# Three-layer relational graph convolution with residual and layer normalization

A Trainium2 kernel in raw Bass, and a series of changes to it. Each change is traced through the code, then its result is given.

Edges are cut into 832 tiles of 128, handled in 208 groups of four. Pool, the sync queue and the act queue gather source rows from DRAM into the 26 group slots of `ring`; DVE builds weighted one-hot matrices, PE multiplies them with the rows, and act's `evacuate` copies the sums out of PSUM. PE then applies the relation weights, and DVE adds the results to windows of `out_t`; the loop repeats for `count_of` passes per layer. After the first two layers the rows are written to `table` for the next gather, and the last layer adds the residual and normalizes each row. Semaphores order all engines and DMAs: `gathered` and the row semaphores release PE, while `a_full`, `ring_free`, `sync_slot_free` and `sync_pass_open` release slots for refilling.

## The inputs

The reference program's inputs, by name, type and shape:

~~~text
x: float32 [6250, 128]
src: int32 [106250]
dst: int32 [106250]
edge_type_8: int32 [106250]
L0_gnn_Ws: float32 [3, 8, 128, 128]
L0_gnn_W_roots: float32 [3, 128, 128]
L0_gnn_bs: float32 [3, 128]
~~~

## The kernel

This version passes the check below. Parts that the changes do not touch are left out, as marked.

~~~python
from contextlib import ExitStack
import concourse.bass as bass
from concourse import mybir
F32 = mybir.dt.float32
BF16 = mybir.dt.bfloat16
I32 = mybir.dt.int32
ALU = mybir.AluOpType
ACT = mybir.ActivationFunctionType
AX = mybir.AxisListType
N = 6250
E = 106250
D = 128
R = 8
L = 3
P = 128
EPS = 1e-5
RAW = -(-E // (P * P))
FULL = E // (P * P)
TAIL = (E - FULL * P * P) // P
REST = E - FULL * P * P - TAIL * P
CT = 16
GT = 4
G = 26
LOOKS = [0, 4, 8, 13, 17, 21, 26]
AHEAD = G // 2
PAIR = 2 * GT
NU = -(-E // (P * CT))
UNITS = 4
NU += -NU % UNITS
NT = NU * CT
assert NT % (G * GT) == 0
NQ = NT // GT
FREES = G // 2
LOADS = 8
SYNC_TILES = 15
ACT_TILES = (8, 11)
WIN = 16
KEYS = R * WIN
BN = 8
CELLS = BN * R
BUCKETS = -(-N // BN)
NEAR = WIN // BN + 1
BWIN = 32
PARTS = 3
NO_TYPE = 2000
BLK = 512
NB = -(-N // BLK)
NS = -(-N // P)
TB = BLK // P
BANKS = 6
PER = NU // UNITS // NB
NTAIL = N - (NS - 1) * P
NPAD = N + WIN
GROUPS = [-AHEAD + lo - LOOKS[3] for lo in LOOKS[3:-1]]
GROUPS += [q for n in range(NQ // G + 1) for q in (n * G + lo for lo in LOOKS[:-1])]
STARTS = [q + AHEAD for q in GROUPS if q + AHEAD < NQ]
def spread(first, last, n):
    return [first + (last - first) * k // max(n - 1, 1) for k in range(n)]
def owners(kind):
    sync = {q * GT + GT - 1: "sync" for q in spread(2, NQ - G, SYNC_TILES)}
    act = {q * GT + GT - 2: "act" for q in spread(26, NQ - 8, ACT_TILES[kind])}
    return {**sync, **act}
OWNERS = [owners(kind) for kind in range(2)]
BPAD = BUCKETS + BWIN
def rgcn(nc, x, src, dst, typ, Ws, Wr, bs, out, table):
    with ExitStack() as ctx:
        def sb(name, shape, dt):
            return ctx.enter_context(nc.sbuf_tensor(name, shape, dt))
        def sem(name):
            return ctx.enter_context(nc.semaphore(name))
        def pair(name):
            return [sem(f"{name}{i}") for i in range(2)]
        ident = sb("ident", [P, P], F32)
        ident_bf = sb("ident_bf", [P, P], BF16)
        zeros = sb("zeros", [P, P], BF16)
        iota_1 = sb("iota_1", [P, P], F32)
        iota_bf = sb("iota_bf", [P, CELLS, CT], BF16)
        ones = sb("ones", [1, P], F32)
        eps = sb("eps", [P, 1], F32)
        low = sb("low", [P, RAW], F32)
        low_i = sb("low_i", [P, RAW], I32)
        low_bkt = sb("low_bkt", [P, RAW], I32)
        high = sb("high", [P, RAW], F32)
        span = sb("span", [P, RAW], F32)
        most_span = sb("most_span", [P, 1], F32)
        src_t = sb("src_t", [P, RAW * P], I32)
        rel_t = sb("rel_t", [P, RAW * P], F32)
        typ_t = sb("typ_t", [P, RAW * P], F32)
        cell_t = sb("cell_t", [P, RAW * P], BF16)
        brel_t = sb("brel_t", [P, RAW * P], F32)
        rel_k = sb("rel_k", [P, NT], F32)
        brel_k = sb("brel_k", [P, NT], F32)
        crel_bf = sb("crel_bf", [P, NT], BF16)
        key = sb("key", [P, NT], F32)
        weight = sb("weight", [P, NT], F32)
        crel_k = weight[:, 0:NT]
        over_f = key[0:1, :]
        count_k = sb("count_k", [1, UNITS + NU], I32)
        base_0 = sb("base_0", [1, NT], I32)
        base_k = sb("base_k", [1, NT], I32)
        bucket_0 = sb("bucket_0", [1, NT], I32)
        bucket_k = sb("bucket_k", [1, NT], I32)
        span_i = sb("span_i", [1, 6], I32)
        passes = sb("passes", [1, 4], I32)
        row_idx = sb("row_idx", [1, 2, P], I32)
        act_row_idx = sb("act_row_idx", [1, 2, P], I32)
        ring = sb("ring", [P, G, GT, D], F32)
        onehot = sb("onehot", [P, 2, GT, KEYS], F32)
        oh_cell = sb("oh_cell", [P, 2, CELLS, GT], BF16)
        oh_cell_t = sb("oh_cell_t", [CELLS, 2, GT * P], BF16)
        count_cell = sb("count_cell", [P, UNITS, CELLS, CT], BF16)
        count_bkt = sb("count_bkt", [P, UNITS, BWIN, CT], BF16)
        oh_bkt = sb("oh_bkt", [P, G * GT, NEAR], BF16)
        picked = sb("picked", [P, G * GT, NEAR, PARTS], F32)
        looked = sb("looked", [P, G * GT], F32)
        sums = sb("sums", [D, 2, R, PAIR, WIN], F32)
        inverse = sb("inverse", [CELLS, BPAD], F32)
        inv_rest = sb("inv_rest", [CELLS, BPAD], F32)
        inv_parts = sb("inv_parts", [CELLS, BPAD, PARTS], BF16)
        with ExitStack() as early:
            def sb_early(name, shape, dt):
                return early.enter_context(nc.sbuf_tensor(name, shape, dt))
            iota_i = sb_early("iota_i", [P, P], I32)
            raw_src = sb_early("raw_src", [P, RAW, P], I32)
            raw_dst = sb_early("raw_dst", [P, RAW, P], I32)
            raw_typ = sb_early("raw_typ", [P, RAW, P], I32)
            bkt_i = sb_early("bkt_i", [P, RAW, P], I32)
            node_i = raw_dst
        h_t = sb("h_t", [D, NB * BLK], F32)
        out_t = sb("out_t", [D, NS * P], F32)
        slots = ring[:, :, :, :].rearrange("p g t d -> p (g t) d")
        rows = slots[:, 0:NB * TB, :]
        h_tail = h_t[:, :].rearrange("p (t d) -> p t d", d=D)[:, NB * TB - 3 * RAW:NB * TB, :]
        sums_flat = sums[:, :, :, :, :].rearrange("p b r t w -> p (b r t w)")
        f_src, f_dst, f_bkt = (h_tail[:, n * RAW:(n + 1) * RAW, :] for n in range(3))
        f_typ, f_cell = (sums_flat[:, n * RAW * P:(n + 1) * RAW * P].rearrange("p (t d) -> p t d", d=P)
                         for n in range(2))
        x_rows = out_t[:, :].rearrange("p (t d) -> p t d", d=D)
        x_again = h_t[:, 0:NS * P].rearrange("p (t d) -> p t d", d=D)
        w_rel = sb("w_rel", [D, R, D], F32)
        w_root = sb("w_root", [D, D], F32)
        bias = sb("bias", [D, 1], F32)
        stats = sb("stats", [P, NS, 6], F32)
        moments = sb("moments", [P, NB * TB, 2], F32)
        std = sb("std", [P, NB * TB], F32)
        rstd = sb("rstd", [P, NB * TB], F32)
        shift = sb("shift", [P, NB * TB], F32)
        ps_a = [ctx.enter_context(nc.psum_tensor(f"ps_a{i}", [P, BLK], F32)) for i in range(2)]
        ps_o = [ctx.enter_context(nc.psum_tensor(f"ps_o{i}", [P, BLK], F32)) for i in range(2)]
        ps_r = [ctx.enter_context(nc.psum_tensor(f"ps_r{i}", [P, BLK], F32)) for i in range(2)]
        ps_c = ps_a + ps_o
        ps_w = [ctx.enter_context(nc.psum_tensor(f"ps_w{i}", [P, BLK], F32)) for i in range(2)]
        dst_in = sem("dst_in")
        typ_in = sem("typ_in")
        src_in = sem("src_in")
        x_in = sem("x_in")
        w_in = sem("w_in")
        table_in = sem("table_in")
        out_in = sem("out_in")
        const_step = sem("const_step")
# ... lines 161 to 174 left out
        first_ready = sem("first_ready")
        unit_full = [sem(f"unit_full{u}") for u in range(UNITS)]
        unit_free = [sem(f"unit_free{u}") for u in range(UNITS)]
        counted = sem("counted")
        windows_free = sem("windows_free")
# ... lines 180 to 197 left out
        sync_pass_open = sem("sync_pass_open")
        sync_step = sem("sync_step")
        sync_idx_in = pair("sync_idx_in")
        sync_rows_in = pair("sync_rows_in")
        act_idx_in = pair("act_idx_in")
        act_rows_in = pair("act_rows_in")
        table_ready_act = sem("table_ready_act")
        gathered = [sem(f"gathered{q}") for q in range(G)]
# ... lines 206 to 226 left out
        def take(eng, credit):
            eng.wait_ge(credit, 1)
            eng.sem_inc(credit, -1)
        def load_value(eng, ap, lo, hi, why):
            _, v = nc.values_load_multi_w_load_instructions(
                ap, engines=[eng.engine], min_val=lo, max_val=hi, skip_runtime_bounds_check_because=why)
            return v
        def load_passes(eng):
            return load_value(eng, passes[0:1, 0:1], 1, BUCKETS + 1, "a span of nodes over the window")[0]
        def load_bases(eng, start, n):
            return load_value(eng, base_k[0:1, bass.ds(start, n)], 0, N, "the chip clamps them to N")
        def load_buckets(eng, start, n):
            return load_value(eng, bucket_k[0:1, bass.ds(start, n)], 0, BUCKETS,
                              "the chip clamps them to the number of buckets")
        def block_cols(n):
            return min(BLK, N - n * BLK)
        def tile_rows(n):
            return min(P, N - n * P)
        def blocks_of(n):
            return range(n * TB, min((n + 1) * TB, NS))
        banks = ps_r + ps_a + ps_o
        block = ctx.enter_context(nc.Block())
        @block.sync
        def _(sp):
            cut = FULL * P * P
            sp.wait_ge(raw_cleared, 3)
            for raw, flat, landed in ((raw_dst, dst, dst_in), (raw_src, src, src_in), (raw_typ, typ, typ_in)):
# ... lines 254 to 260 left out
                if raw is raw_dst:
                    sp.dma_start(raw[TAIL:TAIL + 1, FULL, REST:P],
                                 flat[E - (P - REST):E].rearrange("(p e) -> p e", p=1)).then_inc(landed, 16)
                    for tile in range(TAIL + 1, NT - FULL * P):
                        sp.dma_start(raw[tile:tile + 1, FULL, :],
                                     flat[E - P:E].rearrange("(p e) -> p e", p=1)).then_inc(landed, 16)
            whole = (NS - 1) * P
            sp.dma_start(x_rows[:, 0:NS - 1, :], x[0:whole, :].rearrange("(t p) d -> p t d", p=P))\
              .then_inc(x_in, 16)
            sp.dma_start(x_rows[0:NTAIL, NS - 1, :], x[whole:N, :]).then_inc(x_in, 16)
            def load_weights(layer, landed):
                sp.dma_start(w_rel[:, :, :], Ws[bass.ds(layer, 1), :, :, :].rearrange("l r k d -> k (l r) d"))\
                  .then_inc(w_in, 16)
                sp.dma_start(w_root[:, :], Wr[bass.ds(layer, 1), :, :].rearrange("l k d -> (l k) d"))\
                  .then_inc(w_in, 16)
                sp.dma_start(bias[:, :], bs[bass.ds(layer, 1), :].rearrange("l d -> d l"))\
                  .then_inc(w_in, 16)
                sp.wait_ge(w_in, landed)
                sp.sem_inc(w_ready, 1)
            idx_of = [sp.alloc_register(f"sync_idx_done{b}") for b in range(2)]
            rows_of = [sp.alloc_register(f"sync_rows_done{b}") for b in range(2)]
            for reg in idx_of + rows_of:
                sp.reg_mov(reg, 0)
            def row_numbers(tile, b):
                sp.reg_add(idx_of[b], idx_of[b], 16)
                sp.dma_start(row_idx[0:1, b, :], src[tile * P:(tile + 1) * P].rearrange("(o e) -> o e", o=1))\
                  .then_inc(sync_idx_in[b], 16)
            def gather_rows(source, kind):
                tiles = [i for i in range(NT) if OWNERS[kind].get(i) == "sync"]
                with sp.Fori(0, count_of):
                    take(sp, sync_pass_open)
                    row_numbers(tiles[0], 0)
                    for n, tile in enumerate(tiles):
                        b, q, t = n % 2, tile // GT % G, tile % GT
                        if n + 1 < len(tiles):
                            row_numbers(tiles[n + 1], (n + 1) % 2)
                        rows_before, idx_now = sp.snap(rows_of[b]), sp.snap(idx_of[b])
                        sp.reg_add(rows_of[b], rows_of[b], P * 16)
                        if n >= 2:
                            sp.wait_ge(sync_rows_in[b], rows_before)
                        sp.wait_ge(sync_idx_in[b], idx_now)
                        sp.sem_inc(sync_step, 1)
                        take(sp, sync_step)
                        if tile >= G * GT:
                            take(sp, sync_slot_free)
                        for e in range(0, P, LOADS):
                            node = load_value(sp, row_idx[0:1, b, e:e + LOADS], 0, N - 1,
                                              "the graph's edges join its nodes")
                            for j in range(LOADS):
                                sp.dma_start(ring[e + j:e + j + 1, q, t, :], source[bass.ds(node[j], 1), :])\
                                  .then_inc(sync_rows_in[b], 16)
                    rows_now = [sp.snap(reg) for reg in rows_of]
                    for b in range(2):
                        sp.wait_ge(sync_rows_in[b], rows_now[b])
                    sp.sem_inc(sync_step, 1)
                    take(sp, sync_step)
            load_weights(0, 48)
            take(sp, passes_ready[3])
            count_of = load_passes(sp)
            gather_rows(x, 0)
            with sp.Fori(1, L) as layer:
                for n in range(NB):
                    take(sp, rows_full[n % 2])
                    lo, cols = n * BLK, block_cols(n)
                    if cols == BLK:
                        sp.dma_start(table[lo:lo + BLK, :].rearrange("(t p) d -> p t d", p=P),
                                     rows[:, n * TB:(n + 1) * TB, :]).then_inc(table_in, 16)
                    else:
                        sp.dma_start(table[lo:N, :], rows[0:cols, n * TB, :]).then_inc(table_in, 16)
                sp.wait_ge(table_in, layer * (16 * NB))
                sp.sem_inc(table_ready, 1)
                sp.sem_inc(table_ready_act, 1)
                take(sp, w_used)
                load_weights(layer, layer * 48 + 48)
                gather_rows(table, 1)
            take(sp, h_free)
            sp.dma_start(x_again[:, 0:NS - 1, :], x[0:whole, :].rearrange("(t p) d -> p t d", p=P))\
              .then_inc(x_in, 16)
            sp.dma_start(x_again[0:NTAIL, NS - 1, :], x[whole:N, :]).then_inc(x_in, 16)
            for n in range(NB):
                take(sp, out_full)
                sp.sem_inc(block_free[n % BANKS], 1)
                lo, cols = n * BLK, block_cols(n)
                if cols == BLK:
                    sp.dma_start(out[lo:lo + BLK, :].rearrange("(t p) d -> p t d", p=P),
                                 rows[:, n * TB:(n + 1) * TB, :]).then_inc(out_in, 16)
                else:
                    sp.dma_start(out[lo:N, :], rows[0:cols, n * TB, :]).then_inc(out_in, 16)
            sp.wait_ge(out_in, 16 * NB)
        @block.gpsimd
        def _(pool):
# ... lines 352 to 357 left out
            nc.gpsimd.memset(ones[:, :], 1.0)
            nc.gpsimd.memset(inverse[:, :], 0.0)
            nc.gpsimd.memset(count_k[:, :], 0)
            nc.gpsimd.iota(iota_i[:, :], pattern=[[1, P]], base=0, channel_multiplier=0).then_inc(const_ready, 1)
# ... lines 362 to 378 left out
            take(pool, src_cols_ready)
            with pool.Fori(0, count_of):
                gather(x, 0)
            with pool.Fori(1, L):
                take(pool, table_ready)
                with pool.Fori(0, count_of):
                    gather(table, 1)
        @block.vector
        def _(dve):
            def done(ins):
                ins.then_inc(dve_step, 1)
                dve.wait_ge(dve_step, 1)
                dve.sem_inc(dve_step, -1)
            dve.wait_ge(const_ready, 3)
            nc.vector.tensor_scalar(iota_1[:, :], iota_i[:, :], 1.0, None, ALU.add)
            nc.vector.tensor_copy(iota_bf[:, :, :], iota_i[:, 0:CELLS].unsqueeze(2).broadcast_to([P, CELLS, CT]))
            nc.vector.tensor_copy(ident_bf[:, :], ident[:, :])
            dve.wait_ge(dst_in, 16 * (4 + NT - FULL * P - TAIL - 1))
            nc.vector.tensor_reduce(low_i[:, :], raw_dst[:, :, :], AX.X, ALU.min)
            done(nc.vector.tensor_reduce(high[:, :], raw_dst[:, :, :], AX.X, ALU.max))
            nc.vector.tensor_copy(low[:, :], low_i[:, :])
# ... lines 400 to 411 left out
            nc.vector.tensor_scalar(bkt_i[:, :, :], raw_dst[:, :, :], BN.bit_length() - 1, None,
                                    ALU.arith_shift_right)
            done(nc.vector.tensor_tensor(f_dst[:, :, :], raw_dst[:, :, :],
                                         low_i[:, :].unsqueeze(2).broadcast_to([P, RAW, P]), ALU.subtract))
            dve.sem_inc(rel_ready, 1)
            nc.vector.tensor_scalar(node_i[:, :, :], raw_dst[:, :, :], BN - 1, None, ALU.bitwise_and)
# ... lines 418 to 449 left out
            def cells(q):
                b = q % 2
                take(dve, cell_free[b])
                nc.vector.tensor_tensor(
                    oh_cell[:, b, :, :],
                    cell_t[:, q * GT:(q + 1) * GT].unsqueeze(1).broadcast_to([P, CELLS, GT]),
                    iota_bf[:, :, 0:GT], ALU.is_equal).then_inc(cell_full[b], 1)
            def load_units(entry, n):
                return load_value(dve, count_k[0:1, bass.ds(entry, n)], 0, BUCKETS,
                                  "the chip clamps them to the number of buckets")
            def add_counts(start, h):
                take(dve, unit_free[h])
                take(dve, counted)
                here = inverse[:, bass.ds(start, BWIN)]
                nc.vector.tensor_tensor(here, here, ps_c[h][0:CELLS, 0:BWIN], ALU.add).then_inc(counted, 1)
            take(dve, bkt_rows_ready)
            for b in range(2):
# ... lines 467 to 470 left out
            def first_windows():
                nc.vector.tensor_copy(base_k[:, :], base_0[:, :])
                done(nc.vector.tensor_copy(rel_k[:, :], rel_t[:, 0:NT]))
# ... lines 474 to 507 left out
            def next_windows(look):
                nc.vector.tensor_scalar(base_k[:, :], base_k[:, :], float(WIN), float(N), ALU.add, ALU.min)
                if look:
                    nc.vector.tensor_scalar(bucket_k[:, :], bucket_k[:, :], float(WIN // BN), float(BUCKETS),
                                            ALU.add, ALU.min)
                    nc.vector.tensor_scalar(brel_k[:, :], brel_k[:, :], float(WIN // BN), None, ALU.subtract)
                done(nc.vector.tensor_scalar(rel_k[:, :], rel_k[:, :], float(WIN), None, ALU.subtract))
            def which_bucket(lo, hi):
                tiles = (hi - lo) * GT
                nc.vector.tensor_tensor(
                    oh_bkt[:, 0:tiles, :],
                    brel_k[:, lo * GT:hi * GT].unsqueeze(2).broadcast_to([P, tiles, NEAR]),
                    iota_bf[:, 0:NEAR, 0].unsqueeze(1).broadcast_to([P, tiles, NEAR]), ALU.is_equal)\
                    .then_inc(weights_step, 1)
            def pick(r, tiles):
                take(dve, weights_full[r])
                take(dve, weights_step)
                nc.vector.tensor_tensor(
                    picked[:, 0:tiles, :, :],
                    ps_w[r][:, 0:tiles * NEAR * PARTS].rearrange("p (c w k) -> p c w k", w=NEAR, k=PARTS),
                    oh_bkt[:, 0:tiles, :].unsqueeze(3).broadcast_to([P, tiles, NEAR, PARTS]), ALU.mult)\
                    .then_inc(weights_step, 1)
            def add_parts(r, tiles):
                take(dve, weights_step)
                dve.sem_inc(weights_free[r], 1)
                nc.vector.tensor_reduce(looked[:, 0:tiles],
                                        picked[:, 0:tiles, :, :].rearrange("p c w k -> p c (w k)"),
                                        AX.X, ALU.add).then_inc(weights_step, 1)
            def keep_weights(lo, hi):
                take(dve, weights_step)
                here = weight[:, lo * GT:hi * GT]
                nc.vector.tensor_tensor(here, here, looked[:, 0:(hi - lo) * GT], ALU.max)\
                    .then_inc(weights_step, 1)
            def keys():
                done(nc.vector.tensor_tensor(key[:, :], typ_t[:, 0:NT], rel_k[:, :], ALU.add))
                done(nc.vector.scalar_tensor_tensor(key[:, :], rel_k[:, :], 0.0, key[:, :], ALU.is_ge, ALU.mult))
                done(nc.vector.scalar_tensor_tensor(key[:, :], rel_k[:, :], float(WIN), key[:, :],
                                                    ALU.is_lt, ALU.mult))
            def weigh(q, t):
                b, col = q % 2, q * GT + t
                ins = nc.vector.tensor_scalar(
                    onehot[:, b, t, :], iota_1[:, :], key[:, col:col + 1],
                    weight[:, col:col + 1], ALU.is_equal, ALU.mult)
                if t + 1 == GT:
                    ins.then_inc(oh_full[b], 1)
            def add_out(start, q, t):
                b, at = q // 2 % 2, (q % 2 * GT + t) * WIN
                here = out_t[:, bass.ds(start[t], WIN)]
                take(dve, added)
                nc.vector.tensor_tensor(here, here, ps_o[b][:, at:at + WIN], ALU.add).then_inc(added, 1)
# ... lines 558 to 590 left out
            def layer_sums(look):
                with dve.Fori(0, count_of):
                    if look:
                        dve.sem_inc(windows_full, 1)
                    keys()
                    if look:
                        lo, hi = STARTS[0], STARTS[1]
                        for q in range(AHEAD):
                            cells(q)
                            if q == hi + 1:
                                which_bucket(lo, hi)
                                pick(0, hi * GT)
                                add_parts(0, hi * GT)
                                keep_weights(lo, hi)
                                take(dve, weights_step)
                    take(dve, root_added)
                    for q in range(2):
                        take(dve, oh_free[q % 2])
                        for t in range(GT):
                            weigh(q, t)
                    for q in range(NQ + 2):
                        slot(q, look)
                    dve.wait_ge(added, 1)
                    for s in sums_ready:
                        dve.sem_inc(s, 1)
                    if look:
                        take(dve, windows_free)
                    next_windows(look)
            dve.sem_inc(added, 1)
            take(dve, first_ready)
            for layer in range(L - 1):
                layer_sums(layer == 0)
                for n in range(1, NB, 2):
                    take(dve, block_full[n % BANKS])
                    part, tiles = tile_rows(n * TB), len(blocks_of(n))
                    done(nc.vector.tensor_scalar(
                        rows[0:part, n * TB:n * TB + tiles, :],
                        banks[n % BANKS][0:part, 0:tiles * D].rearrange("p (t d) -> p t d", d=D),
                        0.0, None, ALU.max))
                    dve.sem_inc(rows_full[1], 1)
# ... lines 631 to 633 left out
            def tile_of(n, s):
                return banks[n % BANKS][0:tile_rows(s), (s - n * TB) * D:(s - n * TB + 1) * D]
            def take_stats(n):
                take(dve, block_full[n % BANKS])
                for s in blocks_of(n):
                    ins = nc.vector.bn_stats(stats[0:tile_rows(s), s, :], tile_of(n, s))
                ins.then_inc(stats_in, 1)
            def take_moments(n):
                dve.wait_ge(stats_in, n + 1)
                for s in blocks_of(n):
                    part = tile_rows(s)
                    ins = nc.vector.bn_aggr(moments[0:part, s, :], stats[0:part, s, :])
                ins.then_inc(var_ready, 1)
            def invert(n):
                dve.wait_ge(std_ready, n + 1)
                part, lo, hi = tile_rows(n * TB), n * TB, n * TB + len(blocks_of(n))
                nc.vector.reciprocal(rstd[0:part, lo:hi], std[0:part, lo:hi]).then_inc(rstd_ready, 1)
                dve.wait_ge(rstd_ready, n + 1)
                nc.vector.scalar_tensor_tensor(shift[0:part, lo:hi], moments[0:part, lo:hi, 0], -1.0,
                                               rstd[0:part, lo:hi], ALU.mult, ALU.mult)\
                    .then_inc(shift_ready, 1)
            for n in range(NB + 2):
                if n < NB:
                    take_stats(n)
                if 0 <= n - 2:
                    invert(n - 2)
                if 0 <= n - 1 < NB:
                    take_moments(n - 1)
        @block.scalar
        def _(act):
            def done(ins):
                ins.then_inc(act_step, 1)
                act.wait_ge(act_step, 1)
                act.sem_inc(act_step, -1)
# ... lines 668 to 670 left out
            def to_columns(to):
                for b in range(2):
                    lo, hi = b * BLK, min((b + 1) * BLK, RAW * P)
                    take(act, r_full_act[b])
                    done(nc.scalar.copy(to[:, lo:hi], ps_r[b][:, 0:hi - lo]))
                    act.sem_inc(r_free[b], 1)
            act.wait_ge(src_in, 16 * 3)
            done(nc.scalar.copy(f_src[:, :, :], raw_src[:, :, :]))
            act.sem_inc(src_ready, 1)
            to_columns(src_t)
            act.sem_inc(src_cols_ready, 1)
            act.wait_ge(typ_in, 16 * 3)
            done(nc.scalar.activation(f_typ[:, :, :], raw_typ[:, :, :], ACT.Copy, bias=1.0, scale=float(WIN)))
            act.sem_inc(typ_ready, 1)
            to_columns(rel_t)
# ... lines 686 to 689 left out
            def root_block(n, b):
                cols = block_cols(n)
                take(act, r_full_act[b])
                done(nc.scalar.activation(out_t[:, n * BLK:n * BLK + cols], ps_r[b][:, 0:cols],
                                          ACT.Identity, bias=bias[:, 0:1]))
                act.sem_inc(r_free[b], 1)
            def clear_pad():
                done(nc.scalar.activation(out_t[:, N:NPAD], ident[:, 0:WIN], ACT.Copy, scale=0.0))
# ... lines 698 to 702 left out
            act.sem_inc(first_ready, 1)
            for n in range(NB):
                b, cols = n % 2, block_cols(n)
                take(act, r_full_act[b])
                done(nc.scalar.copy(h_t[:, n * BLK:n * BLK + cols], ps_r[b][:, 0:cols]))
                act.sem_inc(r_free[b], 1)
            for n in range(NB):
                root_block(n, n % 2)
            clear_pad()
            take(act, passes_ready[1])
            count_of = load_passes(act)
            idx_of = [act.alloc_register(f"act_idx_done{b}") for b in range(2)]
            rows_of = [act.alloc_register(f"act_rows_done{b}") for b in range(2)]
            for reg in idx_of + rows_of:
                act.reg_mov(reg, 0)
            def row_numbers(tile, b):
                act.reg_add(idx_of[b], idx_of[b], 16)
                act.dma_start(act_row_idx[0:1, b, :], src[tile * P:(tile + 1) * P].rearrange("(o e) -> o e", o=1))\
                   .then_inc(act_idx_in[b], 16)
            def gather_rows(source, n, tile, e):
                b, q, t = n % 2, tile // GT % G, tile % GT
                if e == 0:
                    rows_before, idx_now = act.snap(rows_of[b]), act.snap(idx_of[b])
                    act.reg_add(rows_of[b], rows_of[b], P * 16)
                    if n >= 2:
                        act.wait_ge(act_rows_in[b], rows_before)
                    act.wait_ge(act_idx_in[b], idx_now)
                    act.sem_inc(act_step, 1)
                    take(act, act_step)
                node = load_value(act, act_row_idx[0:1, b, e:e + LOADS], 0, N - 1,
                                  "the graph's edges join its nodes")
                for j in range(LOADS):
                    act.dma_start(ring[e + j:e + j + 1, q, t, :], source[bass.ds(node[j], 1), :])\
                       .then_inc(act_rows_in[b], 16)
            def turned(q, bank):
                b = q % 2
                take(act, r_full_act[b])
                act.sem_inc(cell_free[b], 1)
                take(act, turned_free[b])
                nc.scalar.copy(oh_cell_t[:, b, :], bank[0:CELLS, :]).then_inc(turned_full[b], 1)
            def evacuate(q, kind):
                a, b, at = q % 2, q // 2 % 2, q % 2 * GT
                take(act, a_full[a])
                act.sem_inc(oh_free[a], 1)
                act.sem_inc(ring_free[q % FREES], 1)
                if any(OWNERS[kind].get((q + G) * GT + t) == "sync" for t in range(GT)):
                    act.sem_inc(sync_slot_free, 1)
                if q % 2 == 0:
                    take(act, sums_free[b])
                nc.scalar.copy(sums[:, b, :, at:at + GT, :].rearrange("p r t w -> p t r w"),
                               ps_a[a][:, :].rearrange("p (t r w) -> p t r w", r=R, t=GT))\
                  .then_inc(a_free if q % 2 == 0 else sums_full[b], 1)
            def layer_sums(source, kind):
                look = kind == 0
                tiles = [i for i in range(NT) if OWNERS[kind].get(i) == "act"]
                steps = []
                for n, tile in enumerate(tiles):
                    first = tile // GT - G + 1
                    steps += [(first + e // LOADS, n, tile, e) for e in range(0, P, LOADS)]
                with act.Fori(0, count_of):
                    act.sem_inc(root_added, 1)
                    for b, tile in enumerate(tiles[0:2]):
                        row_numbers(tile, b)
                    if look:
                        for q in range(AHEAD):
                            turned(q, banks[q % 4])
                    evacuate(0, kind)
                    for q in range(NQ):
                        if q + 1 < NQ:
                            evacuate(q + 1, kind)
                        if look and 1 <= q and q - 1 + AHEAD < NQ:
                            turned(q - 1 + AHEAD, ps_r[(q - 1 + AHEAD) % 2])
                        for at, n, tile, e in steps:
                            if at == q:
                                gather_rows(source, n, tile, e)
                                if e + LOADS == P and n + 2 < len(tiles):
                                    row_numbers(tiles[n + 2], n % 2)
                    rows_now = [act.snap(reg) for reg in rows_of]
                    for b in range(min(len(tiles), 2)):
                        act.wait_ge(act_rows_in[b], rows_now[b])
                    act.sem_inc(sync_pass_open, 1)
                    take(act, sums_ready[1])
            for layer in range(L - 1):
                if layer:
                    take(act, table_ready_act)
                layer_sums(table if layer else x, min(layer, 1))
                for n in range(0, NB, 2):
                    take(act, block_full[n % BANKS])
                    part, tiles = tile_rows(n * TB), len(blocks_of(n))
                    done(nc.scalar.activation(
                        rows[0:part, n * TB:n * TB + tiles, :],
                        banks[n % BANKS][0:part, 0:tiles * D].rearrange("p (t d) -> p t d", d=D), ACT.Relu))
                    act.sem_inc(rows_full[0], 1)
                    act.sem_inc(block_free[n % BANKS], 1)
                done(nc.scalar.activation(h_t[:, 0:N], out_t[:, 0:N], ACT.Relu))
                act.sem_inc(h_ready, 1)
                for n in range(NB):
                    root_block(n, n % 2)
                clear_pad()
            act.sem_inc(h_free, 1)
            take(act, table_ready_act)
            layer_sums(table, 1)
            for n in range(NB + 1):
                if n < NB:
                    part, lo, hi = tile_rows(n * TB), n * TB, n * TB + len(blocks_of(n))
                    act.wait_ge(var_ready, n + 1)
                    nc.scalar.activation(std[0:part, lo:hi], moments[0:part, lo:hi, 1], ACT.Sqrt,
                                         bias=eps[0:part, 0:1]).then_inc(std_ready, 1)
                if n > 0:
                    act.wait_ge(shift_ready, n)
                    for s in blocks_of(n - 1):
                        at, part = (s - (n - 1) * TB) * D, tile_rows(s)
                        ins = nc.scalar.activation(rows[0:part, s, :], banks[(n - 1) % BANKS][0:part, at:at + D],
                                                   ACT.Identity, bias=shift[0:part, s:s + 1],
# ... lines 817 to 819 left out
        def _(pe):
# ... lines 821 to 830 left out
            def to_columns(raw):
                for b in range(2):
                    take(pe, r_free[b])
                    for n in range(b * TB, min((b + 1) * TB, RAW)):
                        ins = nc.tensor.transpose(ps_r[b][:, (n - b * TB) * P:(n - b * TB + 1) * P],
                                                  raw[:, n, :], ident[:, :])
                    ins.then_inc(r_full_act[b], 1)
            take(pe, src_ready)
            to_columns(f_src)
            take(pe, low_ready)
            take(pe, r_free[0])
            nc.tensor.matmul(ps_r[0][0:1, 0:P], most_span[:, :], ident[:, :], start=True, stop=True)\
                .then_inc(r_full_dve[0], 1)
            for b in range(2):
                take(pe, r_free[b])
                for n in range(b * TB, min((b + 1) * TB, RAW)):
                    ins = nc.tensor.matmul(ps_r[b][0:1, (n - b * TB) * P:(n - b * TB + 1) * P],
                                           low[:, n:n + 1], ident[:, :], start=True, stop=True)
                ins.then_inc(r_full_dve[b], 1)
            take(pe, rel_ready)
            to_columns(f_dst)
            take(pe, bkt_ready)
            to_columns(f_bkt)
            to_columns(f_cell)
            take(pe, reach_ready)
            for b in range(2):
                lo, hi = b * BLK, min((b + 1) * BLK, NT)
                take(pe, r_free[b])
                nc.tensor.matmul(ps_r[b][:, 0:hi - lo], ones[:, :], over_f[:, lo:hi], start=True, stop=True)\
                    .then_inc(r_full_dve[b], 1)
            take(pe, typ_ready)
            to_columns(f_typ)
            def take_r():
                for b in range(2):
                    take(pe, r_free[b])
            def give_r():
                for b in range(2):
                    pe.sem_inc(r_free[b], 1)
            def send_blocks(transpose):
                for n in range(NB):
                    if n >= BANKS:
                        take(pe, block_free[n % BANKS])
                    for s in blocks_of(n):
                        ins = transpose(banks[n % BANKS], s, (s - n * TB) * P, tile_rows(s))
                    ins.then_inc(block_full[n % BANKS], 1)
                for i in range(BANKS):
                    take(pe, block_free[i])
            def to_rows(bank, s, at, part):
                return nc.tensor.transpose(bank[0:part, at:at + D], out_t[:, s * P:s * P + part], ident[:, :])
            def root_block(n, b):
                take(pe, r_free[b])
                nc.tensor.matmul(ps_r[b][:, 0:block_cols(n)], w_root[:, :],
                                 h_t[:, n * BLK:n * BLK + block_cols(n)],
                                 start=True, stop=True).then_inc(r_full_act[b], 1)
            def count_units():
                for h in range(UNITS):
                    take(pe, unit_full[h])
                    for t in range(CT):
                        ins = nc.tensor.matmul(ps_c[h][0:CELLS, 0:BWIN], count_cell[:, h, :, t],
                                               count_bkt[:, h, :, t], start=(t == 0), stop=(t == CT - 1))
                    ins.then_inc(unit_free[h], 1)
# ... lines 892 to 915 left out
            def turn(q, bank):
                b = q % 2
                take(pe, cell_full[b])
                for t in range(GT):
                    ins = nc.tensor.matmul(bank[0:CELLS, t * P:(t + 1) * P], oh_cell[:, b, :, t], ident_bf[:, :],
                                           start=True, stop=True)
                ins.then_inc(r_full_act[b], 1)
# ... lines 923 to 948 left out
            def sum_edges(q, kind):
# ... lines 950 to 953 left out
                if b == 0:
                    take(pe, a_free)
                pe.wait_ge(gathered[q % G], pe.snap(done_of[q % G]))
                for t in range(GT):
                    who = OWNERS[kind].get(q * GT + t)
                    if who:
                        n = sum(OWNERS[kind].get(i) == who for i in range(q * GT + t))
                        reg = rows_of[who][n % 2]
                        pe.reg_add(reg, reg, P * 16)
                        pe.wait_ge(rows_in[who][n % 2], pe.snap(reg))
                for t in range(GT):
                    ins = nc.tensor.matmul(ps_a[b][:, t * KEYS:(t + 1) * KEYS], ring[:, q % G, t, :],
# ... lines 966 to 976 left out
            def layer_sums(kind):
                look = kind == 0
                take_r()
                with pe.Fori(0, count_of):
                    if look:
                        take(pe, windows_full)
                        turn(0, banks[0])
                        turn(1, banks[1])
                        for q in range(AHEAD):
                            if q + 2 < AHEAD:
                                turn(q + 2, banks[(q + 2) % 4])
                            look_up(q)
                    sum_edges(0, kind)
                    for q in range(NQ):
                        if q + 1 < NQ:
                            sum_edges(q + 1, kind)
                        if q % 2 == 1:
                            apply_types(q // 2)
                        if look and 1 <= q and q - 1 + AHEAD < NQ:
                            turn(q - 1 + AHEAD, ps_r[(q - 1 + AHEAD) % 2])
                        if look and 2 <= q and q - 2 + AHEAD < NQ:
                            look_up(q - 2 + AHEAD)
                    if look:
                        pe.sem_inc(windows_free, 1)
                    take(pe, sums_ready[0])
# ... lines 1002 to 1011 left out
            def with_residual(bank, s, at, part):
                nc.tensor.matmul(bank[0:part, at:at + D], out_t[:, s * P:s * P + part], ident[:, :],
                                 start=True, stop=False)
                return nc.tensor.matmul(bank[0:part, at:at + D], ident[0:part, 0:part], x_again[0:part, s, :],
                                        start=False, stop=True)
            pe.wait_ge(x_in, 64)
            send_blocks(with_residual)
_INS = ["x", "src", "dst", "edge_type_8", "L0_gnn_Ws", "L0_gnn_W_roots", "L0_gnn_bs"]
def kernel(**inputs):
# ... lines 1021 to 1026 left out
    for name in _INS:
        a = _np.ascontiguousarray(inputs[name])
        arrays[f"in_{name}"] = a
        args.append(nc.dram_tensor(f"in_{name}", a.shape, _mybir.dt.from_np(a.dtype), kind="ExternalInput").ap())
    out = nc.dram_tensor("out_rows", (N, D), F32, kind="ExternalOutput").ap()
    table = nc.dram_tensor("node_table", (N, D), F32, kind="Internal").ap()
# ... lines 1033 to 1036 left out
~~~

## The check

Each version is built for the chip and then run in the instruction-level simulator with its race detector on. The run must end, and the outputs must be finite and agree with the reference within bounds. A version can fail by a data race (a PSUM bank conflict among them), a semaphore race, a deadlock, NaN or inf, wrong values, a read of memory that it has not written, or a refusal by the build. The simulator fills memory that was never written with NaN and refuses most reads of bytes that still belong to an earlier tile.

## Change 1, to the kernel above

~~~diff
--- before.py
+++ after.py
@@ -34,6 +34,7 @@
 LOADS = 8
 SYNC_TILES = 15
 ACT_TILES = (8, 11)
+ACT_ROWS = 8
 WIN = 16
 KEYS = R * WIN
 BN = 8
@@ -294,11 +295,9 @@
                         b, q, t = n % 2, tile // GT % G, tile % GT
                         if n + 1 < len(tiles):
                             row_numbers(tiles[n + 1], (n + 1) % 2)
-                        rows_before, idx_now = sp.snap(rows_of[b]), sp.snap(idx_of[b])
+                        sp.wait_ge(sync_rows_in[b], sp.snap(rows_of[b]))
                         sp.reg_add(rows_of[b], rows_of[b], P * 16)
-                        if n >= 2:
-                            sp.wait_ge(sync_rows_in[b], rows_before)
-                        sp.wait_ge(sync_idx_in[b], idx_now)
+                        sp.wait_ge(sync_idx_in[b], sp.snap(idx_of[b]))
                         sp.sem_inc(sync_step, 1)
                         take(sp, sync_step)
                         if tile >= G * GT:
@@ -309,11 +308,6 @@
                             for j in range(LOADS):
                                 sp.dma_start(ring[e + j:e + j + 1, q, t, :], source[bass.ds(node[j], 1), :])\
                                   .then_inc(sync_rows_in[b], 16)
-                    rows_now = [sp.snap(reg) for reg in rows_of]
-                    for b in range(2):
-                        sp.wait_ge(sync_rows_in[b], rows_now[b])
-                    sp.sem_inc(sync_step, 1)
-                    take(sp, sync_step)
             load_weights(0, 48)
             take(sp, passes_ready[3])
             count_of = load_passes(sp)
@@ -722,11 +716,9 @@
             def gather_rows(source, n, tile, e):
                 b, q, t = n % 2, tile // GT % G, tile % GT
                 if e == 0:
-                    rows_before, idx_now = act.snap(rows_of[b]), act.snap(idx_of[b])
+                    act.wait_ge(act_rows_in[b], act.snap(rows_of[b]))
                     act.reg_add(rows_of[b], rows_of[b], P * 16)
-                    if n >= 2:
-                        act.wait_ge(act_rows_in[b], rows_before)
-                    act.wait_ge(act_idx_in[b], idx_now)
+                    act.wait_ge(act_idx_in[b], act.snap(idx_of[b]))
                     act.sem_inc(act_step, 1)
                     take(act, act_step)
                 node = load_value(act, act_row_idx[0:1, b, e:e + LOADS], 0, N - 1,
@@ -755,7 +747,7 @@
             def layer_sums(source, kind):
                 look = kind == 0
                 tiles = [i for i in range(NT) if OWNERS[kind].get(i) == "act"]
-                steps = []
+                steps, turns = [], 16 + 2
                 for n, tile in enumerate(tiles):
                     first = tile // GT - G + 1
                     steps += [(first + e // LOADS, n, tile, e) for e in range(0, P, LOADS)]
@@ -777,9 +769,6 @@
                                 gather_rows(source, n, tile, e)
                                 if e + LOADS == P and n + 2 < len(tiles):
                                     row_numbers(tiles[n + 2], n % 2)
-                    rows_now = [act.snap(reg) for reg in rows_of]
-                    for b in range(min(len(tiles), 2)):
-                        act.wait_ge(act_rows_in[b], rows_now[b])
                     act.sem_inc(sync_pass_open, 1)
                     take(act, sums_ready[1])
             for layer in range(L - 1):
~~~

In the sync and act queues, this change removes the end-of-pass waits on `sync_rows_in` and `act_rows_in` and makes every tile wait for its semaphore's earlier rows. Two things are to be checked: whether PE's waits in `sum_edges` cover every gathered row before its `ring` slot is rewritten, and whether `row_idx` and `act_row_idx` are fully read before the next pass reloads them.

A tile issues 16 groups of `LOADS` = 8 row DMAs, each adding 16: 2048, which is `P * 16`. Before a tile, `sp.wait_ge(sync_rows_in[b], sp.snap(rows_of[b]))` demands everything issued earlier on that semaphore, earlier passes included, and act does the same. One tile per semaphore is in flight, so a full count means landed rows. In `sum_edges` PE counts the owner's earlier tiles to get the same `n`, adds `P * 16` and waits on `rows_in[who][n % 2]` before its matmuls read `ring[:, q % G, t, :]`. Act's `evacuate` takes `a_full[a]` for each of the 208 groups before crediting `ring_free` or `sync_slot_free`. Every row has landed and been read before its slot is rewritten.

Node numbers go from `row_idx` into registers that address those same DMAs, so landed rows imply finished reads. PE's wait, `a_full` and act's `evacuate(207)` precede `act.sem_inc(sync_pass_open, 1)`, and `take(sp, sync_pass_open)` stands ahead of `row_numbers(tiles[0], 0)`. Act reloads `act_row_idx` in its next trip, after that same `evacuate(207)`. Both reloads are ordered.

Verdict: it passes the check.

Result: the version passed the check.

## Change 2, on top of change 1

~~~diff
--- before.py
+++ after.py
@@ -295,9 +295,11 @@
                         b, q, t = n % 2, tile // GT % G, tile % GT
                         if n + 1 < len(tiles):
                             row_numbers(tiles[n + 1], (n + 1) % 2)
-                        sp.wait_ge(sync_rows_in[b], sp.snap(rows_of[b]))
+                        rows_before, idx_now = sp.snap(rows_of[b]), sp.snap(idx_of[b])
                         sp.reg_add(rows_of[b], rows_of[b], P * 16)
-                        sp.wait_ge(sync_idx_in[b], sp.snap(idx_of[b]))
+                        if n >= 2:
+                            sp.wait_ge(sync_rows_in[b], rows_before)
+                        sp.wait_ge(sync_idx_in[b], idx_now)
                         sp.sem_inc(sync_step, 1)
                         take(sp, sync_step)
                         if tile >= G * GT:
@@ -308,6 +310,11 @@
                             for j in range(LOADS):
                                 sp.dma_start(ring[e + j:e + j + 1, q, t, :], source[bass.ds(node[j], 1), :])\
                                   .then_inc(sync_rows_in[b], 16)
+                    rows_now = [sp.snap(reg) for reg in rows_of]
+                    for b in range(2):
+                        sp.wait_ge(sync_rows_in[b], rows_now[b])
+                    sp.sem_inc(sync_step, 1)
+                    take(sp, sync_step)
             load_weights(0, 48)
             take(sp, passes_ready[3])
             count_of = load_passes(sp)
~~~

This change gives the sync queue's `gather_rows` its `n >= 2` guard and end-of-pass wait on `sync_rows_in` again, leaving the act queue without such a wait. Two things are to be checked: whether `rows_before`, `idx_now` and `rows_now` equal the row and index counts issued at their waits, and whether act's `sync_pass_open` comes only after every `ring` slot the next pass refills has been read.

`rows_before` is snapped ahead of `sp.reg_add(rows_of[b], rows_of[b], P * 16)`, so it holds the rows issued on its semaphore before tile `n`. `idx_now` is snapped after `row_numbers(tiles[n + 1], (n + 1) % 2)`, which adds 16 to the other register only, so it counts its own semaphore's loads through tile `n`. Each tile makes 128 DMAs of 16, or 2048. With 15 tiles, a pass adds 8 × 2048 = 16384 to semaphore 0 and 7 × 2048 = 14336 to semaphore 1, and `rows_now` reads these sums, added to those of earlier passes, after the last tile. That wait drains both, so the next trip's first two tiles need no guard.

Act runs `evacuate(0)` to `evacuate(207)`, each taking `a_full[a]`, before `act.sem_inc(sync_pass_open, 1)`. Sync fills tiles 11 and 59 without a slot credit; groups 184 and 196 read those slots last in a pass, and both have been evacuated. The other 13 tiles take `sync_slot_free`, and `evacuate` gives 13 credits, at groups 1 to 156. Act's last tile lies in group 200, whose rows PE awaits before its matmul, so act's rows have landed too.

Verdict: it passes the check.

Result: the version passed the check.

## Change 3, on top of change 1

~~~diff
--- before.py
+++ after.py
@@ -131,11 +131,8 @@
         out_t = sb("out_t", [D, NS * P], F32)
         slots = ring[:, :, :, :].rearrange("p g t d -> p (g t) d")
         rows = slots[:, 0:NB * TB, :]
-        h_tail = h_t[:, :].rearrange("p (t d) -> p t d", d=D)[:, NB * TB - 3 * RAW:NB * TB, :]
-        sums_flat = sums[:, :, :, :, :].rearrange("p b r t w -> p (b r t w)")
-        f_src, f_dst, f_bkt = (h_tail[:, n * RAW:(n + 1) * RAW, :] for n in range(3))
-        f_typ, f_cell = (sums_flat[:, n * RAW * P:(n + 1) * RAW * P].rearrange("p (t d) -> p t d", d=P)
-                         for n in range(2))
+        f_src, f_dst, f_typ, f_bkt, f_cell = (
+            h_t[:, :].rearrange("p (t d) -> p t d", d=D)[:, n * RAW:(n + 1) * RAW, :] for n in range(5))
         x_rows = out_t[:, :].rearrange("p (t d) -> p t d", d=D)
         x_again = h_t[:, 0:NS * P].rearrange("p (t d) -> p t d", d=D)
         w_rel = sb("w_rel", [D, R, D], F32)
~~~

This change places `f_src`, `f_dst`, `f_typ`, `f_bkt` and `f_cell` one after another from the first column of `h_t`. Two things are to be checked: whether writing each spares all bytes of `raw_src`, `raw_dst`, `raw_typ` and `bkt_i` still to be read, given where `early` leaves `h_t`, and whether PE has transposed all five before act copies the node columns into `h_t`.

`early` closes before `h_t` is allocated, so `h_t` starts where `iota_i` stood: 512 bytes per partition of `iota_i`, then 3584 each of `raw_src`, `raw_dst`, `raw_typ` and `bkt_i`. `f_dst` takes bytes 3584 to 7168, and `raw_dst` starts at 4096. DVE reads `raw_dst` again for `node_i` after writing `f_dst`, so the masks go wrong. This is a fault, but the `done` around the write of `f_dst` orders that write before this read, so these two are not a race.

At the second place, act's copies of node columns into `h_t` stand in its strict FIFO queue after its `to_columns` calls, later than its first write there, and do not decide.

That first write meets a buffer outside the four. `f_src` takes bytes 0 to 3584, and the first 512 are `iota_i`. Act's `done(nc.scalar.copy(f_src[:, :, :], raw_src[:, :, :]))` waits on `src_in`, which counts DMAs. DVE reads `iota_i` into `iota_1` after `const_ready` and signals nothing that this copy awaits. The write and the read are unordered: a data race, raised long before outputs are compared.

Verdict: it fails with a data race.

Result: the version failed with a data race.

~~~text
RaceCondition: Single-core race (core 0)
WRITE(h_t) without proper synchronization with prior op READ(iota_i) which is DVE instruction #1, but this WRITE is only synchronized with DVE instructions through #0.
Prior Instruction I-33753 : DVE TensorScalarPtr wait:S[const_ready]>=3 out=[dt.float32@iota_1_set:[[128, 128], [1, 128]]] in=[dt.int32@iota_i_set:[[128, 128], [1, 128]], 1] op0=AluOpType.add reverse0=False op1=AluOpType.bypass reverse1=False apply_transpose=False is_tensor_scalar_addr=False is_scalar_tensor_tensor=False is_tensor_tensor_scan=False negate_second_output=False 
Current Instruction I-64158 : ACT TensorCopy wait:S[src_in]>=48 out=[dt.float32@h_t_set:[[6656, 128], [1, 896]]] in=[dt.int32@raw_src_set:[[896, 128], [1, 896]]]  update:S[act_step]++1
~~~

## Change 4, on top of change 1

~~~diff
--- before.py
+++ after.py
@@ -105,19 +105,28 @@
         passes = sb("passes", [1, 4], I32)
         row_idx = sb("row_idx", [1, 2, P], I32)
         act_row_idx = sb("act_row_idx", [1, 2, P], I32)
+        act_cols = sb("act_cols", [D, 2, P], F32)
+        dve_row_idx = sb("dve_row_idx", [1, 2, P], I32)
+        dve_cols = sb("dve_cols", [D, 2, P], F32)
         ring = sb("ring", [P, G, GT, D], F32)
         onehot = sb("onehot", [P, 2, GT, KEYS], F32)
         oh_cell = sb("oh_cell", [P, 2, CELLS, GT], BF16)
         oh_cell_t = sb("oh_cell_t", [CELLS, 2, GT * P], BF16)
-        count_cell = sb("count_cell", [P, UNITS, CELLS, CT], BF16)
-        count_bkt = sb("count_bkt", [P, UNITS, BWIN, CT], BF16)
         oh_bkt = sb("oh_bkt", [P, G * GT, NEAR], BF16)
-        picked = sb("picked", [P, G * GT, NEAR, PARTS], F32)
         looked = sb("looked", [P, G * GT], F32)
         sums = sb("sums", [D, 2, R, PAIR, WIN], F32)
-        inverse = sb("inverse", [CELLS, BPAD], F32)
-        inv_rest = sb("inv_rest", [CELLS, BPAD], F32)
-        inv_parts = sb("inv_parts", [CELLS, BPAD, PARTS], BF16)
+        with ExitStack() as first:
+            def sb_first(name, shape, dt):
+                return first.enter_context(nc.sbuf_tensor(name, shape, dt))
+            count_cell = sb_first("count_cell", [P, UNITS, CELLS, CT], BF16)
+            count_bkt = sb_first("count_bkt", [P, UNITS, BWIN, CT], BF16)
+            picked = sb_first("picked", [P, G * GT, NEAR, PARTS], F32)
+            inverse = sb_first("inverse", [CELLS, BPAD], F32)
+            inv_rest = sb_first("inv_rest", [CELLS, BPAD], F32)
+            inv_parts = sb_first("inv_parts", [CELLS, BPAD, PARTS], BF16)
+        x_again = sb("x_again", [P, NS, D], F32)
+        spare = 2 * (UNITS * (CELLS + BWIN) * CT + BPAD * PARTS) + 4 * (G * GT * NEAR * PARTS + 2 * BPAD - NS * D)
+        sb("x_again_rest", [P, -(-spare // 4) + 16], F32)
         with ExitStack() as early:
             def sb_early(name, shape, dt):
                 return early.enter_context(nc.sbuf_tensor(name, shape, dt))
@@ -137,7 +146,6 @@
         f_typ, f_cell = (sums_flat[:, n * RAW * P:(n + 1) * RAW * P].rearrange("p (t d) -> p t d", d=P)
                          for n in range(2))
         x_rows = out_t[:, :].rearrange("p (t d) -> p t d", d=D)
-        x_again = h_t[:, 0:NS * P].rearrange("p (t d) -> p t d", d=D)
         w_rel = sb("w_rel", [D, R, D], F32)
         w_root = sb("w_root", [D, D], F32)
         bias = sb("bias", [D, 1], F32)
~~~

This change gives `x_again` its own buffer over the space of the counting and lookup buffers, with `x_again_rest` as padding, and adds three unused buffers. Two things are to be checked: whether `x_again` and `x_again_rest` together span all of that space, so `early` buffers start beyond it, and whether every access to `picked`, `inverse` and `inv_parts` ends before sp, past `h_free`, loads `x_again`.

`first` frees 8192 bytes per partition for `count_cell`, 4096 for `count_bkt`, 3744 for `picked`, 3256 each for `inverse` and `inv_rest`, and 4884 for `inv_parts`: 27428. `x_again` takes 49 × 512 = 25088. `spare` is 2340, so `x_again_rest` holds 585 + 16 floats, 2404 bytes. The two make 27492, leaving 64 bytes for rounding of starts, and `early` begins beyond the freed space.

Lookups run under `look`, in layer 0 alone, and counting into `inverse` serves them. `add_parts`, the last reader of `picked`, increments `weights_step`, which `keep_weights` takes. DVE's queue puts this ahead of the ReLU blocks behind `dve.sem_inc(rows_full[1], 1)`, six of which sp takes in its first trip of `sp.Fori(1, L)`, before `h_free`. PE calls its last `look_up`, for group 207, at `q` = 196, ahead of `sum_edges(207, kind)`. The PSUM page of the Trainium skill says matmuls complete in program order, so act's `evacuate(207)` follows the reads of `inv_parts`. `act.sem_inc(h_free, 1)` comes a whole layer later, so the load of `x_again` meets no live buffer.

Verdict: it passes the check.

Result: the version passed the check.

## Change 5, on top of change 1

~~~diff
--- before.py
+++ after.py
@@ -131,11 +131,8 @@
         out_t = sb("out_t", [D, NS * P], F32)
         slots = ring[:, :, :, :].rearrange("p g t d -> p (g t) d")
         rows = slots[:, 0:NB * TB, :]
-        h_tail = h_t[:, :].rearrange("p (t d) -> p t d", d=D)[:, NB * TB - 3 * RAW:NB * TB, :]
-        sums_flat = sums[:, :, :, :, :].rearrange("p b r t w -> p (b r t w)")
-        f_src, f_dst, f_bkt = (h_tail[:, n * RAW:(n + 1) * RAW, :] for n in range(3))
-        f_typ, f_cell = (sums_flat[:, n * RAW * P:(n + 1) * RAW * P].rearrange("p (t d) -> p t d", d=P)
-                         for n in range(2))
+        f_src, f_dst, f_typ, f_bkt, f_cell = (
+            slots[:, G * GT - (n + 1) * RAW:G * GT - n * RAW, :] for n in range(5))
         x_rows = out_t[:, :].rearrange("p (t d) -> p t d", d=D)
         x_again = h_t[:, 0:NS * P].rearrange("p (t d) -> p t d", d=D)
         w_rel = sb("w_rel", [D, R, D], F32)
~~~

This change places `f_src`, `f_dst`, `f_typ`, `f_bkt` and `f_cell` in the last 35 tile slots of `ring`. Two things are to be checked: whether Pool's `gather`, released by `src_cols_ready`, writes those slots only after PE has transposed all five, and whether the sync queue's `gather_rows`, released by `passes_ready[3]` and `sync_pass_open`, does so too.

`ring` has 104 tile slots: `f_src` takes 97 to 103, `f_dst` 90 to 96, `f_typ` 83 to 89, `f_bkt` 76 to 82 and `f_cell` 69 to 75. Act increments `src_cols_ready` right after `to_columns(src_t)`, whose two takes of `r_full_act` cover the 7 transposes of `f_src`. The other 28 stand later in PE's queue: `f_dst` after `rel_ready`, `f_bkt` and `f_cell` after `bkt_ready`, `f_typ` after `typ_ready`. Pool's `gather(x, 0)` is released by `take(pool, src_cols_ready)`. The lowest of the 35 slots, 69, is the second tile of group 17 and the first tile of `f_cell`. Pool's rows of `x` go there with no order against PE's transpose of `f_cell`. That is a data race on `ring`: cell numbers can be replaced by node features before PE reads them.

The sync queue's groups are 2, 14, 27, 40 and on to 182, always with tile 3 of the group. Modulo 26 they give 0, 1, 2, 13 and 14, so slots 3, 7, 11, 55 and 59. All lie below 69, so its `gather_rows` touches none of the five views.

Verdict: it fails with a data race.

Result: the version failed with a data race.

~~~text
RaceCondition: Single-core race (core 0)
WRITE(ring) without proper synchronization with prior op READ(ring) which is PE instruction #30, but this WRITE is only synchronized with PE instructions through #8. The current op is SDMA packets on SWDGE queue 0 (qPoolDynamic) engines 0,1,2,3,4,5,6,7,8,9,10,11,12,13,14,15 (#67 on engine 0).
Prior Instruction I-97626 :  PE Matmult out=[dt.float32@ps_r0_set:[[512, 128], [1, 128]]] in=[dt.float32@ident_set:[[128, 128], [1, 128]], dt.float32@ring_set+8832:[[13312, 128], [1, 128]]] start_tensor_calc=True stop_tensor_calc=True is_transpose=True tile_size=(128, 128) tile_position=(0, 0) 
[cut]
~~~
